# A change to a kernel

A Trainium2 kernel in raw Bass. Each change is traced through the code before it is run; then its result is given, and at the end why.

## The inputs

From the reference program:

~~~python
kernel_name = 'mk_conv_preact_d1_conv_nchw128_r2_c775bd'
_drawn_inputs = setup_inputs
def setup_inputs(seed: int=0):
    np.random.seed(seed)
    _w = jnp.asarray
    def _rec_inputs():
        import jax
        import jax.numpy as jnp
        _gk = jax.random.key(seed)
        x = -0.0002091 + 1 * jax.random.normal(jax.random.fold_in(_gk, 1), (32, 64, 56, 56), jnp.float32)
        return x
    x = _rec_inputs()
    def _L0_conv_setup():
        import jax, jax.numpy as jnp
        import numpy as np
        from jax import lax
        BN_EPS = 1e-05
        W_BITS = 8
        def quantize_weight(w, bits):
            qmax = 2.0 ** (bits - 1) - 1.0
            scale = jnp.max(jnp.abs(w)) / qmax
            wq = jnp.round(w / scale) * scale
            return w + lax.stop_gradient(wq - w)
        def conv3x3(x, w, b):
            y = lax.conv_general_dilated(x, w, window_strides=(1, 1), padding=((1, 1), (1, 1)), dimension_numbers=('NCHW', 'OIHW', 'NCHW'))
            return y + b[None, :, None, None]
        def batchnorm(x, gamma, beta):
            mu = jnp.mean(x, axis=(0, 2, 3), keepdims=True)
            var = jnp.var(x, axis=(0, 2, 3), keepdims=True)
            xhat = (x - mu) * lax.rsqrt(var + BN_EPS)
            return gamma[None, :, None, None] * xhat + beta[None, :, None, None]
        key = jax.random.key(seed)
        ks = jax.random.split(key, 5)
        N, C, H, W = (32, 64, 56, 56)
        x = jax.random.normal(ks[0], (N, C, H, W), dtype=jnp.float32)
        w1 = jax.random.normal(ks[1], (C, C, 3, 3), dtype=jnp.float32) * 0.05
        b1 = jax.random.normal(ks[2], (C,), dtype=jnp.float32) * 0.01
        w2 = jax.random.normal(ks[3], (C, C, 3, 3), dtype=jnp.float32) * 0.05
        b2 = jax.random.normal(ks[4], (C,), dtype=jnp.float32) * 0.01
        return {'x': x, 'w1': w1, 'b1': b1, 'gamma1': jnp.ones((C,), jnp.float32), 'beta1': jnp.zeros((C,), jnp.float32), 'w2': w2, 'b2': b2, 'gamma2': jnp.ones((C,), jnp.float32), 'beta2': jnp.zeros((C,), jnp.float32)}
    _L0_conv_all = _L0_conv_setup()
    _L0_conv_in = {k: v for k, v in _L0_conv_all.items() if k in ('w1', 'b1', 'gamma1', 'beta1', 'w2', 'b2', 'gamma2', 'beta2')}
    del _L0_conv_all
    return {'x': x, 'L0_conv_w1': _L0_conv_in['w1'], 'L0_conv_b1': _L0_conv_in['b1'], 'L0_conv_gamma1': _L0_conv_in['gamma1'], 'L0_conv_beta1': _L0_conv_in['beta1'], 'L0_conv_w2': _L0_conv_in['w2'], 'L0_conv_b2': _L0_conv_in['b2'], 'L0_conv_gamma2': _L0_conv_in['gamma2'], 'L0_conv_beta2': _L0_conv_in['beta2']}
def setup_inputs(seed=0):
    import zlib
    import numpy as np
    out = dict(_drawn_inputs(seed))
    spreads = {'L0_conv_gamma1': (1.0, 0.2),
     'L0_conv_beta1': (0.0, 0.1),
     'L0_conv_gamma2': (1.0, 0.2),
     'L0_conv_beta2': (0.0, 0.1)}
    factors = {}
    for name, (base, spread) in spreads.items():
        noise = np.random.default_rng([zlib.crc32(name.encode()), seed]).standard_normal(out[name].shape)
        drawn = base * np.exp(spread * noise) if base else spread * noise
        out[name] = jnp.asarray(drawn.astype(out[name].dtype))
    for name, factor in factors.items():
        out[name] = (out[name] * factor).astype(out[name].dtype)
    return out
~~~

## The kernel

This version passes the check below. Parts that the changes do not touch are left out, as marked.

~~~python
from contextlib import ExitStack
import concourse.bass as bass
from concourse import mybir
F32 = mybir.dt.float32
F16 = mybir.dt.float16
BF16 = mybir.dt.bfloat16
U32 = mybir.dt.uint32
ALU = mybir.AluOpType
ACT = mybir.ActivationFunctionType
AX = mybir.AxisListType
P = 128
BODY = 4
GN_EPS = 1e-5
BN_EPS = 1e-5
QMAX = 127.0
ROUND = 12582912.0
GN_SCALE = 512.0
BN_SCALE = 64.0
def conv_block_kernel(nc, x, w1, b1, g1, be1, w2, b2, g2, be2, out):
    NIMG, C, H, W = x.shape
    assert C == 64 and H % 2 == 0
    J = H // 2
    KB = J + 1
    WP = W + 2
    PIX = J * W
    ROWS_PER_BANK = 7
    NCH = J // ROWS_PER_BANK
    CH = ROWS_PER_BANK * W
    NPAIR = NCH // 2
    assert J % (2 * ROWS_PER_BANK) == 0 and NIMG % BODY == 0 and CH <= 512
    RES = 20
    SPILL = NIMG - RES
    assert RES % BODY == 0 and SPILL % BODY == 0 and SPILL <= RES - 2 * BODY + BODY
    GRP = 2
    with ExitStack() as ctx:
        def sb(name, shape, dt):
            return ctx.enter_context(nc.sbuf_tensor(name, shape, dt))
        def psum(name, shape, dt):
            return ctx.enter_context(nc.psum_tensor(name, shape, dt))
        def sem(name):
            return ctx.enter_context(nc.semaphore(name))
        y1_spill = nc.dram_tensor("y1_spill", [SPILL, P, PIX], F32, kind="Internal").ap()
        y2_spill = nc.dram_tensor("y2_spill", [SPILL, C, H, W], F32, kind="Internal").ap()
# ... lines 44 to 48 left out
        stage = sb("stage", [P, 2, J, W], F32)
        wmat = [sb(f"wmat{n}", [P, 3, 2, P], BF16) for n in (1, 2)]
        wraw = [sb(f"wraw{n}", [P, C * 9], F32) for n in (1, 2)]
# ... lines 52 to 55 left out
        par = sb("par", [P, 6], F32)
        wstat = sb("wstat", [P, 8], F32)
        qscale = sb("qscale", [P, 2], F32)
        evac_scale = sb("evac_scale", [P, 2], F32)
        pow2 = sb("pow2", [P, 2], F32)
        pabs = sb("pabs", [P, 2], F32)
# ... lines 62 to 83 left out
        params_loaded = sem("params_loaded")
        weights_loaded = [sem(f"weights_loaded{n}") for n in (1, 2)]
        masks_zeroed = sem("masks_zeroed")
        masks_made = sem("masks_made")
        pads_zeroed = sem("pads_zeroed")
        wprep = sem("wprep")
        absmax_ready = sem("absmax_ready")
        absmax_all = sem("absmax_all")
        quantised = sem("quantised")
        transposed = sem("transposed")
        wmat_ready = sem("wmat_ready")
        x_loaded = [sem(f"x_loaded{b}") for b in range(4)]
        gn_tuples = sem("gn_tuples")
        gn_step_a = sem("gn_step_a")
        gn_moments = sem("gn_moments")
        gn_combined = sem("gn_combined")
        gn_step_b = sem("gn_step_b")
        gn_copied = sem("gn_copied")
        gn_var_ready = sem("gn_var_ready")
        gn_sd_ready = sem("gn_sd_ready")
        gn_coef_ready = sem("gn_coef_ready")
        act_ready = [sem(f"act_ready{n}") for n in (1, 2)]
# ... lines 106 to 108 left out
        pair_evac = [[sem(f"pair_evac{n}_{p}") for p in range(2)] for n in (1, 2)]
        stage_read = [sem(f"stage_read{n}") for n in (1, 2)]
        stage_stored = [[sem(f"stage_stored{n}_{b}") for b in range(2)] for n in (1, 2)]
        bn_tuples = [sem(f"bn_tuples{n}") for n in (1, 2)]
        bn_step = [sem(f"bn_step{n}") for n in (1, 2)]
        bn_sums = [sem(f"bn_sums{n}") for n in (1, 2)]
# ... lines 115 to 126 left out
        out_stored = [sem(f"out_stored{b}") for b in range(4)]
        A1, B1, A2, B2 = (bn_w[:, n, c:c + 1] for n in (0, 1) for c in (10, 11))
        def odd_even(ap):
            return ap.rearrange("c (j h) w -> h c j w", h=2)
        def run_slots(eng, start, stop, body):
            n = (stop - start) // BODY
            if n >= 2 and (stop - start) % BODY == 0:
                with eng.Fori(0, n) as it:
                    for k in range(BODY):
                        body(it * BODY + (start + k), start + k)
            else:
                for i in range(start, stop):
                    body(i, i)
        def image_of(q, r):
            return q if r < SPILL else q + SPILL if r < RES else q - RES + SPILL
# ... lines 142 to 144 left out
        def _(sp):
            def load_x(j, r):
                b = r % 4
                if r >= 4:
                    sp.wait_ge(act_ready[0], j - 3)
                src = odd_even(x[j])
                sp.dma_start(xin[0:C, b, 1:KB, :], src[1]).then_inc(x_loaded[b], 16)
                sp.dma_start(xin[C:P, b, 0:J, :], src[0]).then_inc(x_loaded[b], 16)
            load_x(0, 0)
            for h in range(2):
                sp.dma_start(wraw[0][C * h:C * h + C, :], w1.rearrange("o i a b -> o (i a b)")).then_inc(weights_loaded[0], 16)
            load_x(1, 1)
            for col, v in enumerate((b1, g1, be1, b2, g2, be2)):
                for h in range(2):
                    sp.dma_start(par[C * h:C * h + C, col:col + 1], v.rearrange("(c a) -> c a", a=1)).then_inc(params_loaded, 16)
            for h in range(2):
                sp.dma_start(wraw[1][C * h:C * h + C, :], w2.rearrange("o i a b -> o (i a b)")).then_inc(weights_loaded[1], 16)
            for j in range(2, 5):
                load_x(j, j)
            def pass1(i, r):
                if r + 5 < NIMG:
                    load_x(i + 5, r + 5)
                b = r % 2
                sp.wait_ge(pair_evac[0][1], i + 1)
                done = stage_stored[0][b]
                if r < SPILL:
                    for h in range(2):
                        sp.dma_start(y1_spill[i, C * h:C * h + C, :],
                                     stage[C * h:C * h + C, b].rearrange("p j w -> p (j w)")).then_inc(done, 16)
                else:
                    base = (i - SPILL) * KB
                    sp.dma_start(slots_sb[0:C, bass.ds(base + 1, J), :], stage[C:P, b]).then_inc(done, 16)
                    sp.dma_start(slots_sb[C:P, bass.ds(base, J), :], stage[0:C, b]).then_inc(done, 16)
            run_slots(sp, 0, SPILL, pass1)
            run_slots(sp, SPILL, NIMG - 2 * BODY, pass1)
            run_slots(sp, NIMG - 2 * BODY, NIMG - BODY, pass1)
            run_slots(sp, NIMG - BODY, NIMG, pass1)
            for b in range(2):
                sp.wait_ge(stage_stored[0][b], 16 * NIMG)
            def load_y1(p, r):
                b = r % 4
                base = (p - RES) * KB
                img = p - RES
                sp.dma_start(slots_sb[0:C, bass.ds(base + 1, J), :],
                             y1_spill[img, C:P, :].rearrange("p (j w) -> p j w", w=W)).then_inc(y1_loaded[b], 16)
                sp.dma_start(slots_sb[C:P, bass.ds(base, J), :],
                             y1_spill[img, 0:C, :].rearrange("p (j w) -> p j w", w=W)).then_inc(y1_loaded[b], 16)
            def load_x3(q, r, img):
                b = r % 4
                if r >= 4:
                    sp.wait_ge(out_ready, q - 3)
                src = x[img].rearrange("c (h r) w -> h c r w", h=2)
                for h in range(2):
                    sp.dma_start(xin[C * h:C * h + C, b, 0:J, :], src[h]).then_inc(x3_loaded[b], 16)
            def pass2(i, r):
                if RES <= r + 4 < NIMG:
                    sp.wait_ge(act_ready[1], i + 1)
                    load_y1(i + 4, r + 4)
                b = r % 2
                sp.wait_ge(pair_evac[1][1], i + 1)
                done = stage_stored[1][b]
                if r < SPILL:
                    dst = odd_even(y2_spill[i])
                    for h in range(2):
                        for part in range(2):
                            sp.dma_start(dst[h][:, part * J // 2:(part + 1) * J // 2, :],
                                         stage[C * h:C * h + C, b, part * J // 2:(part + 1) * J // 2]).then_inc(done, 16)
                else:
                    base = (i if r < RES else i - RES) * KB
                    for h in range(2):
                        for part in range(2):
                            sp.dma_start(
                                slots_sb[C * part:C * part + C, bass.ds(base + h, J // 2, 2), :],
                                stage[C * h:C * h + C, b, part * J // 2:(part + 1) * J // 2]).then_inc(done, 16)
            run_slots(sp, 0, SPILL, pass2)
            run_slots(sp, SPILL, RES - BODY, pass2)
            run_slots(sp, RES - BODY, RES, pass2)
            sp.wait_ge(act_ready[0], NIMG)
            for q in range(4):
                load_x3(q, q, q)
            run_slots(sp, RES, NIMG - BODY, pass2)
            run_slots(sp, NIMG - BODY, NIMG, pass2)
            for b in range(2):
                sp.wait_ge(stage_stored[1][b], 32 * NIMG)
            def store_out(q, r):
                sp.wait_ge(out_ready, q + 1)
                dst = out[image_of(q, r)].rearrange("c (h r) w -> h c r w", h=2)
                for h in range(2):
                    sp.dma_start(dst[h], ubuf[r % 4][C * h:C * h + C]).then_inc(out_stored[r % 4], 16)
            def pass3(q, r):
                n, m = q + 4, r + 4
                load_x3(n, m, image_of(n, m))
                if m >= RES:
                    for h in range(2):
                        sp.dma_start(slots_sb[C * h:C * h + C, bass.ds((n - RES) * KB, J), :],
                                     y2_spill[n - RES].rearrange("c (h r) w -> h c r w", h=2)[h]).then_inc(y2_loaded[m % 4], 16)
                store_out(q, r)
            for start, stop in ((0, SPILL - 4), (SPILL - 4, SPILL), (SPILL, RES - 4), (RES - 4, RES), (RES, NIMG - 4)):
# ... lines 243 to 245 left out
            for b in range(4):
                sp.wait_ge(out_stored[b], 8 * NIMG)
        @block.gpsimd
        def _(pool):
            nc.gpsimd.memset(ident[:, :], 0.0).then_inc(masks_zeroed, 1)
            nc.gpsimd.memset(gn_avg[:, :], 0.0).then_inc(masks_zeroed, 1)
            nc.gpsimd.memset(bn_avg[:, :], 0.0).then_inc(masks_zeroed, 1)
            zeroed = 0
            for n in range(2):
                for padding in (wpad[n][:, :, 0:5:4, :], hi[:, n, :, 0:WP:WP - 1], lo[:, n, :, 0:WP:WP - 1],
                                act[0:C, n, 0, :], act[C:P, n, KB - 1, :]):
                    if zeroed:
                        pool.wait_ge(pads_zeroed, zeroed)
                    nc.gpsimd.memset(padding, 0.0).then_inc(pads_zeroed, 1)
                    zeroed += 1
            pool.wait_ge(masks_zeroed, 3)
            made = 0
            def diagonal(m, pattern, base, fill):
                nonlocal made
                if made:
                    pool.wait_ge(masks_made, made)
                nc.gpsimd.affine_select(out=m, in_=m, compare_op=ALU.not_equal, fill=fill, base=base,
                                        pattern=pattern, channel_multiplier=1).then_inc(masks_made, 1)
                made += 1
            diagonal(ident[:, :], [[-1, C]], 0, 1.0)
            for other_half in (0, C, -C):
                for second in range(GRP):
                    diagonal(gn_avg[:, :].rearrange("p (h g e) -> p h g e", h=2, e=GRP),
                             [[-C, 2], [-GRP, C // GRP], [0, GRP]], other_half - second, 0.25)
                diagonal(bn_avg[:, :], [[-1, P]], other_half, 0.5 * BODY / NIMG)
            assert made == 10
            for n in range(2):
                pool.wait_ge(absmax_ready, n + 1)
                nc.gpsimd.partition_all_reduce(wstat[:, n + 2:n + 3], wstat[:, n:n + 1], P,
                                               bass.bass_isa.ReduceOp.max).then_inc(absmax_all, 1)
        @block.scalar
        def _(sc):
            def split_hi(ph, i, r):
                k = r % 2
                sc.wait_ge(act_ready[ph], i + 1)
                if r >= 2:
                    sc.wait_ge(pair_done[ph][1], i - 1)
                nc.scalar.copy(hi[:, k, :, 1:1 + W], act[:, k]).then_inc(hi_ready[ph], 1)
            def normalise(ph, i, r, rows, func, scale, bias):
                k = r % 2
                if r >= 2:
                    sc.wait_ge(lo_ready[ph], i - 1)
                nc.scalar.activation(act[:, k, 1:J, :], rows(0, P, 1, J), func, bias=bias(0, P), scale=scale(0, P))
                nc.scalar.activation(act[C:P, k, 0, :], rows(C, P, 0, 1), func, bias=bias(C, P), scale=scale(C, P))
                nc.scalar.activation(act[0:C, k, J, :], rows(0, C, J, KB), func, bias=bias(0, C),
                                     scale=scale(0, C)).then_inc(act_ready[ph], 1)
            def normalise_x(i, r):
                m = r % 2
                sc.wait_ge(gn_coef_ready, i + 2 - m)
                normalise(0, i, r, lambda a, b, k0, k1: xin[a:b, r % 4, k0:k1, :].rearrange("p k w -> p (k w)") if k1 - k0 == 1 else xin[a:b, r % 4, k0:k1, :],
                          ACT.Identity, lambda a, b: gn_s[a:b, m:m + 1], lambda a, b: gn_b[a:b, m:m + 1])
            def normalise_y1(i, r):
                if r >= RES:
                    sc.wait_ge(y1_loaded[r % 4], i * 8 + (32 - 8 * (r % 4) - 8 * RES))
                base = (i if r < RES else i - RES) * KB
                normalise(1, i, r, lambda a, b, k0, k1: slots_sb[a:b, bass.ds(base + k0, k1 - k0), :],
                          ACT.Relu, lambda a, b: A1[a:b, :], lambda a, b: B1[a:b, :])
            def evacuate(ph, i, r, p):
                b = r % 2
                if p == 0 and r >= 2:
                    sc.wait_ge(stage_stored[ph][b], (i - b) * (16 if ph == 0 else 32))
                    sc.wait_ge(stage_read[ph], i - 1)
                sc.wait_ge(pair_done[ph][p], i + 1)
                rows = 2 * ROWS_PER_BANK
                nc.scalar.activation(
                    stage[:, b, p * rows:(p + 1) * rows, :].rearrange("q (n j) w -> q n (j w)", n=2),
                    conv_ps[:, 2 * p:2 * p + 2, 0:CH], ACT.Identity, bias=par[:, 3 * ph:3 * ph + 1],
                    scale=evac_scale[:, ph:ph + 1]).then_inc(pair_evac[ph][p], 1)
            def gn_sqrt(i, r):
                sc.wait_ge(gn_var_ready, i + 4)
                nc.scalar.activation(gn_sd[:, :], gn_var[:, :], ACT.Sqrt).then_inc(gn_sd_ready, 2)
            def pass1(i, r):
                if r % 2 == 0 and r + 3 < NIMG:
                    gn_sqrt(i, r)
                if 0 <= r + 1 < NIMG:
                    split_hi(0, i + 1, r + 1)
                if r >= 0:
                    evacuate(0, i, r, 0)
                if r + 2 < NIMG:
                    normalise_x(i + 2, r + 2)
                if r >= 0:
                    evacuate(0, i, r, 1)
            sc.wait_ge(pads_zeroed, 10)
            sc.wait_ge(params_loaded, 12 * 16)
            sc.wait_ge(wmat_ready, 2)
            run_slots(sc, -2, 2, pass1)
            run_slots(sc, 2, NIMG - 2, pass1)
            run_slots(sc, NIMG - 2, NIMG, pass1)
            def bn_sqrt(ph):
                sc.wait_ge(bn_var_ready[ph], 1)
                nc.scalar.activation(bn_sd[:, ph:ph + 1], bn_w[:, ph, 3:4], ACT.Sqrt).then_inc(bn_sd_ready[ph], 1)
            bn_sqrt(0)
            sc.wait_ge(bn_coef_ready[0], 1)
            for b in range(2):
                sc.wait_ge(stage_stored[0][b], 16 * NIMG)
            def pass2(i, r):
                if 0 <= r + 1 < NIMG:
                    split_hi(1, i + 1, r + 1)
                if r >= 0:
                    evacuate(1, i, r, 0)
                if r + 2 < NIMG:
                    normalise_y1(i + 2, r + 2)
                if r >= 0:
                    evacuate(1, i, r, 1)
            run_slots(sc, -2, 2, pass2)
            run_slots(sc, 2, RES - 2, pass2)
            run_slots(sc, RES - 2, NIMG - 2, pass2)
            run_slots(sc, NIMG - 2, NIMG, pass2)
            bn_sqrt(1)
            sc.wait_ge(skip_coef, 2)
            for b in range(2):
                sc.wait_ge(stage_stored[1][b], 32 * NIMG)
            def pass3(q, r):
                sc.wait_ge(out_stored[r % 4], (q - r % 4) * 8)
                if r >= RES:
                    sc.wait_ge(y2_loaded[r % 4], q * 8 + (32 - 8 * (r % 4) - 8 * RES))
                base = (q if r < RES else q - RES) * KB
                img = image_of(q, r)
                nc.scalar.activation(ubuf[r % 4], slots_sb[:, bass.ds(base, J), :], ACT.Identity,
                                     bias=skip_b[:, bass.ds(img, 1)], scale=A2).then_inc(u_ready, 1)
            run_slots(sc, 0, SPILL, pass3)
            run_slots(sc, SPILL, RES, pass3)
            run_slots(sc, RES, NIMG, pass3)
        @block.vector
        def _(dve):
            steps = 0
            def setup_step(ins):
                nonlocal steps
                steps += 1
                ins.then_inc(wprep, 1)
                dve.wait_ge(wprep, steps)
            for n in range(2):
                dve.wait_ge(weights_loaded[n], 32)
                nc.vector.tensor_reduce(wstat[:, n:n + 1], wraw[n][:, :], AX.X, ALU.max,
                                        apply_absolute_value=True).then_inc(absmax_ready, 1)
            dve.wait_ge(params_loaded, 12 * 16)
            setup_step(nc.vector.tensor_reduce(pabs[:, 0:1], par[:, 1:3], AX.X, ALU.add, apply_absolute_value=True))
            setup_step(nc.vector.tensor_scalar(pabs[:, 1:2].bitcast(U32), pabs[:, 0:1].bitcast(U32), 0x7F800000, None, ALU.bitwise_and))
            setup_step(nc.vector.tensor_scalar(pow2[:, 0:1], pabs[:, 1:2], 2.0 ** -60, None, ALU.max))
            setup_step(nc.vector.reciprocal(pabs[:, 0:1], pow2[:, 0:1]))
            setup_step(nc.vector.tensor_scalar(pow2[:, 1:2], pabs[:, 0:1], BN_SCALE, None, ALU.mult))
            dve.wait_ge(pads_zeroed, 10)
            for n in range(2):
                dve.wait_ge(absmax_all, n + 1)
                setup_step(nc.vector.tensor_scalar(qscale[:, n:n + 1], wstat[:, n + 2:n + 3], 1.0 / QMAX, None, ALU.mult))
                setup_step(nc.vector.reciprocal(wstat[:, n + 4:n + 5], qscale[:, n:n + 1]))
                setup_step(nc.vector.tensor_scalar(wraw[n][0:C, :], wraw[n][0:C, :], wstat[0:C, n + 4:n + 5], ROUND, ALU.mult, ALU.add))
                nc.vector.tensor_scalar(
                    wpad[n][:, :, 1:4, :].rearrange("o kx ky i -> o i ky kx"),
                    wraw[n][0:C, :].rearrange("o (i ky kx) -> o i ky kx", ky=3, kx=3), ROUND, None,
                    ALU.subtract).then_inc(quantised, 1)
                setup_step(nc.vector.tensor_scalar(evac_scale[:, n:n + 1], qscale[:, n:n + 1],
                                                   1.0 / (GN_SCALE, BN_SCALE)[n], None, ALU.mult))
                dve.wait_ge(transposed, n + 1)
                if n == 0:
                    nc.vector.tensor_copy(wmat[0][:, :, :, :], wt_ps[0][:, :, :, :]).then_inc(wmat_ready, 1)
                else:
                    nc.vector.tensor_scalar(wmat[1][:, :, :, :], wt_ps[1][:, :, :, :], pow2[:, 0:1], None,
                                            ALU.mult).then_inc(wmat_ready, 1)
            def gn_stats(i, r):
                b, m = r % 4, r % 2
                dve.wait_ge(x_loaded[b], i * 8 + (32 - 8 * b))
                if m == 0:
                    dve.wait_ge(gn_moments, i)
                third = (J - 1) // 3
                for t in range(3):
                    nc.vector.bn_stats(gn_tup[:, m, t, :], xin[:, b, 1 + t * third:1 + (t + 1) * third, :].rearrange("p k w -> p (k w)"))
                nc.vector.bn_stats(gn_tup[C:P, m, 3, :], xin[C:P, b, 0, :])
                nc.vector.bn_stats(gn_tup[0:C, m, 3, :], xin[0:C, b, J, :]).then_inc(gn_tuples, 1)
            A_STEPS = 2
            def gn_chain_a_waits(i, r):
                dve.wait_ge(gn_tuples, i + 1)
                dve.wait_ge(gn_combined, i - 1)
            def gn_chain_a(i, r):
                for m in range(2):
                    ins = nc.vector.bn_aggr(gn_mv[:, m, :], gn_tup[:, m].rearrange("p a b -> p (a b)"))
                ins.then_inc(gn_step_a, 1)
                dve.wait_ge(gn_step_a, i)
                nc.vector.tensor_tensor(gn_sq[:, :], gn_mv[:, :, 0], gn_mv[:, :, 0], ALU.mult).then_inc(gn_step_a, 1)
                dve.wait_ge(gn_step_a, i + 1)
                nc.vector.tensor_tensor(gn_mv[:, :, 1], gn_mv[:, :, 1], gn_sq[:, :], ALU.add).then_inc(gn_moments, 2)
            B1_STEPS, B2_STEPS = 3, 7
            def chain(semaphore, base):
                n = 0
                def step(ins):
                    nonlocal n
                    n += 1
                    ins.then_inc(semaphore, 1)
                    dve.wait_ge(semaphore, base + n)
                return step
            def gn_chain_b1(i, r):
                step = chain(gn_step_b, (i + 2) * 5)
                dve.wait_ge(gn_combined, i + 4)
                dve.wait_ge(act_ready[0], i + 2)
                step(nc.vector.tensor_copy(gn_g[:, :, :].rearrange("p a b -> p (a b)"), stat_ps[:, 0:4]))
                step(nc.vector.tensor_tensor(gn_tmp[:, 0, :], gn_g[:, :, 0], gn_g[:, :, 0], ALU.mult))
                step(nc.vector.tensor_tensor(gn_tmp[:, 1, :], gn_g[:, :, 1], gn_tmp[:, 0, :], ALU.subtract))
                nc.vector.tensor_scalar(gn_var[:, :], gn_tmp[:, 1, :], 0.0, GN_EPS, ALU.max, ALU.add).then_inc(gn_var_ready, 2)
            def gn_chain_b2(i, r):
                step = chain(gn_step_b, (i + 2) * 5 + B1_STEPS)
                dve.wait_ge(gn_sd_ready, i + 4)
                step(nc.vector.reciprocal(gn_tmp[:, 2, :], gn_sd[:, :]))
                step(nc.vector.tensor_tensor(gn_tmp[:, 0, :], gn_tmp[:, 2, :], gn_tmp[:, 2, :], ALU.mult))
                step(nc.vector.tensor_tensor(gn_tmp[:, 1, :], gn_tmp[:, 0, :], gn_var[:, :], ALU.mult))
                step(nc.vector.tensor_scalar(gn_tmp[:, 3, :], gn_tmp[:, 1, :], -0.5 * GN_SCALE, 1.5 * GN_SCALE, ALU.mult, ALU.add))
                step(nc.vector.tensor_tensor(gn_s[:, :], gn_tmp[:, 3, :], gn_tmp[:, 2, :], ALU.mult))
                step(nc.vector.scalar_tensor_tensor(out=gn_b[:, :], in0=gn_g[:, :, 0], scalar=-1.0, in1=gn_s[:, :],
                                                    op0=ALU.mult, op1=ALU.mult))
                step(nc.vector.tensor_copy(gn_s_all[:, bass.ds(i + 2, 2)], gn_s[:, :]))
                nc.vector.tensor_copy(gn_b_all[:, bass.ds(i + 2, 2)], gn_b[:, :]).then_inc(gn_coef_ready, 2)
            def split_lo(ph, i, r):
                k = r % 2
                dve.wait_ge(hi_ready[ph], i + 1)
                nc.vector.tensor_tensor(lo[:, k, :, 1:1 + W], act[:, k], hi[:, k, :, 1:1 + W], ALU.subtract).then_inc(lo_ready[ph], 1)
            def bn_stats(ph, i, r, p):
                dve.wait_ge(pair_evac[ph][p], i + 1)
                if r % BODY == 0 and p == 0:
                    dve.wait_ge(bn_sums[ph], i)
                rows = ROWS_PER_BANK
                for c in range(2 * p, 2 * p + 2):
                    ins = nc.vector.bn_stats(bn_tup[:, (r % BODY) * NCH + c, :],
                                             stage[:, r % 2, c * rows:(c + 1) * rows, :].rearrange("q j w -> q (j w)"))
                if p == NPAIR - 1:
                    ins.then_inc(stage_read[ph], 1)
            def bn_accumulate(ph, i, r):
                step = chain(bn_step[ph], i - (BODY - 1) + 1)
                dve.wait_ge(bn_sums[ph], i - (BODY - 1))
                dve.wait_ge(stage_read[ph], i + 1)
                nc.vector.memset(bn_sq[:, :], 0.0).then_inc(bn_step[ph], 1)
                step(nc.vector.bn_aggr(bn_mv[:, :], bn_tup[:, :, :].rearrange("p a b -> p (a b)")))
                step(nc.vector.tensor_tensor(bn_sq[:, :], bn_mv[:, 0:1], bn_mv[:, 0:1], ALU.mult))
                step(nc.vector.tensor_tensor(bn_mv[:, 1:2], bn_mv[:, 1:2], bn_sq[:, :], ALU.add))
                nc.vector.tensor_tensor(bn_acc[ph][:, :], bn_acc[ph][:, :], bn_mv[:, :], ALU.add).then_inc(bn_sums[ph], BODY)
            def bn_coefficients(ph):
                step = chain(bn_chain[ph], 0)
                v = lambda c: bn_w[:, ph, c:c + 1]
                gamma, beta = par[:, 3 * ph + 1:3 * ph + 2], par[:, 3 * ph + 2:3 * ph + 3]
                dve.wait_ge(bn_combined[ph], 1)
                step(nc.vector.tensor_copy(bn_w[:, ph, 0:2], stat_ps[:, 0:2]))
                step(nc.vector.tensor_tensor(v(2), v(0), v(0), ALU.mult))
                step(nc.vector.tensor_tensor(v(4), v(1), v(2), ALU.subtract))
                nc.vector.tensor_scalar(v(3), v(4), 0.0, BN_EPS, ALU.max, ALU.add).then_inc(bn_var_ready[ph], 1)
                dve.wait_ge(bn_sd_ready[ph], 1)
                step(nc.vector.reciprocal(v(5), bn_sd[:, ph:ph + 1]))
                step(nc.vector.tensor_tensor(v(6), v(5), v(5), ALU.mult))
                step(nc.vector.tensor_tensor(v(7), v(6), v(3), ALU.mult))
                step(nc.vector.tensor_scalar(v(8), v(7), -0.5, 1.5, ALU.mult, ALU.add))
                step(nc.vector.tensor_tensor(v(9), v(8), v(5), ALU.mult))
                step(nc.vector.tensor_tensor(v(6), v(9), gamma, ALU.mult))
                step(nc.vector.tensor_tensor(v(7), v(0), v(6), ALU.mult))
                step(nc.vector.tensor_tensor(v(8), beta, v(7), ALU.subtract))
                if ph == 0:
                    step(nc.vector.tensor_tensor(v(10), v(6), pow2[:, 1:2], ALU.mult))
                    nc.vector.tensor_tensor(v(11), v(8), pow2[:, 1:2], ALU.mult).then_inc(bn_coef_ready[ph], 1)
                else:
                    step(nc.vector.tensor_copy(v(10), v(6)))
                    nc.vector.tensor_scalar(skip_s[:, :], gn_s_all[:, :], 1.0 / GN_SCALE, None, ALU.mult).then_inc(skip_coef, 1)
                    nc.vector.tensor_scalar(skip_b[:, :], gn_b_all[:, :], 1.0 / GN_SCALE, v(8), ALU.mult, ALU.add).then_inc(skip_coef, 1)
            def pass1(i, r):
                if r % 2 == 0 and r + 3 < NIMG and r >= -2:
                    gn_chain_b1(i, r)
                if r >= -2 and 0 <= r + 1 < NIMG:
                    split_lo(0, i + 1, r + 1)
                if r % 2 == 0 and r + 3 < NIMG and r >= -2:
                    gn_chain_b2(i, r)
                if r + 4 < NIMG:
                    gn_stats(i + 4, r + 4)
                if r % 2 == 1 and r + 4 < NIMG:
                    gn_chain_a_waits(i + 4, r + 4)
                if r >= 0:
                    bn_stats(0, i, r, 0)
                if r % 2 == 1 and r + 4 < NIMG:
                    gn_chain_a(i + 4, r + 4)
                if r >= 0:
                    bn_stats(0, i, r, 1)
                    if r % BODY == BODY - 1:
                        bn_accumulate(0, i, r)
            for n in range(2):
                setup_step(nc.vector.memset(bn_acc[n][:, :], 0.0))
            run_slots(dve, -4, 0, pass1)
            run_slots(dve, 0, NIMG - BODY, pass1)
            run_slots(dve, NIMG - BODY, NIMG, pass1)
            bn_coefficients(0)
            def pass2(i, r):
                if 0 <= r + 1 < NIMG:
                    split_lo(1, i + 1, r + 1)
                if r >= 0:
                    bn_stats(1, i, r, 0)
                    bn_stats(1, i, r, 1)
                    if r % BODY == BODY - 1:
                        bn_accumulate(1, i, r)
            run_slots(dve, -1, 0, pass2)
            run_slots(dve, 0, NIMG - BODY, pass2)
            run_slots(dve, NIMG - BODY, NIMG, pass2)
            bn_coefficients(1)
            dve.wait_ge(skip_coef, 2)
            def pass3(q, r):
                img = image_of(q, r)
                u, xs = ubuf[r % 4], xin[:, r % 4, 0:J, :]
                dve.wait_ge(x3_loaded[r % 4], q * 8 + (32 - 8 * (r % 4)))
                dve.wait_ge(u_ready, q + 1)
                nc.vector.scalar_tensor_tensor(out=u, in0=xs, scalar=skip_s[:, bass.ds(img, 1)], in1=u,
                                               op0=ALU.mult, op1=ALU.add).then_inc(sum_ready, 1)
                dve.wait_ge(sum_ready, q + 1)
                nc.vector.scalar_tensor_tensor(out=u, in0=u, scalar=0.0, in1=xs,
                                               op0=ALU.max, op1=ALU.add).then_inc(out_ready, 1)
            run_slots(dve, 0, SPILL, pass3)
            run_slots(dve, SPILL, RES, pass3)
            run_slots(dve, RES, NIMG, pass3)
        @block.tensor
        def _(pe):
            pe.wait_ge(masks_made, 10)
            for n in range(2):
                pe.wait_ge(quantised, n + 1)
                for kx in range(3):
                    for pair, o, ky in ((0, 0, 1), (0, 1, 0), (1, 0, 3), (1, 1, 2)):
                        mm = nc.tensor.transpose(wt_ps[n][:, kx, pair, o * C:(o + 1) * C],
                                                 wpad[n][:, kx, ky:ky + 2, :].rearrange("o a i -> o (a i)"), ident[:, :])
                mm.then_inc(transposed, 1)
            def gn_combine(i, r):
                pe.wait_ge(gn_moments, i + 4)
                pe.wait_ge(gn_var_ready, i + 2)
                nc.tensor.matmul(stat_ps[:, 0:4], gn_avg[:, :], gn_mv[:, :, :].rearrange("p a b -> p (a b)"),
                                 start=True, stop=True).then_inc(gn_combined, 2)
            def conv(ph, i, r):
                k = r % 2
                pe.wait_ge(hi_ready[ph], i + 1)
                pe.wait_ge(lo_ready[ph], i + 1)
                for p in range(NPAIR):
                    pe.wait_ge(pair_evac[ph][p], i)
                    for kx in range(3):
                        for pair in range(2):
                            for part in (hi, lo):
                                for c in range(2 * p, 2 * p + 2):
                                    k0 = c * ROWS_PER_BANK + pair
                                    first = kx == 0 and pair == 0 and part is hi
                                    last = kx == 2 and pair == 1 and part is lo
                                    mm = nc.tensor.matmul(conv_ps[:, c, 0:CH], wmat[ph][:, kx, pair, :],
                                                          part[:, k, k0:k0 + ROWS_PER_BANK, kx:kx + W],
                                                          start=first, stop=last)
                    mm.then_inc(pair_done[ph][p], 1)
            def pass1(i, r):
                if r % 2 == 0 and r + 3 < NIMG:
                    gn_combine(i, r)
                if r >= 0:
                    conv(0, i, r)
            pe.wait_ge(wmat_ready, 2)
            run_slots(pe, -2, 0, pass1)
            run_slots(pe, 0, NIMG - BODY, pass1)
            run_slots(pe, NIMG - BODY, NIMG, pass1)
            def bn_combine(ph):
                pe.wait_ge(bn_sums[ph], NIMG)
                nc.tensor.matmul(stat_ps[:, 0:2], bn_avg[:, :], bn_acc[ph][:, :], start=True, stop=True).then_inc(bn_combined[ph], 1)
            bn_combine(0)
            run_slots(pe, 0, NIMG, lambda i, r: conv(1, i, r))
            bn_combine(1)
_INS = ['x', 'L0_conv_w1', 'L0_conv_b1', 'L0_conv_gamma1', 'L0_conv_beta1',
        'L0_conv_w2', 'L0_conv_b2', 'L0_conv_gamma2', 'L0_conv_beta2']
def kernel(**inputs):
    import numpy as _np
    import concourse.bacc as _bacc
# ... lines 612 to 615 left out
    for name in _INS:
        a = _np.ascontiguousarray(inputs[name])
        arrays[f"in_{name}_dram"] = a
        args.append(nc.dram_tensor(f"in_{name}_dram", a.shape, _mybir.dt.from_np(a.dtype), kind="ExternalInput").ap())
    shape = inputs["x"].shape
    args.append(nc.dram_tensor("out_0_dram", shape, _mybir.dt.float32, kind="ExternalOutput").ap())
# ... lines 622 to 625 left out
~~~

## The check

Each version is built for the chip and then run in the instruction-level simulator with its race detector on. The run must end, and the outputs must be finite and agree with the reference within bounds. A version can fail by a data race, a semaphore race, a deadlock, NaN or inf, wrong values, a read of memory that it has not written, or a refusal by the build. The simulator fills memory that was never written with NaN and refuses most reads of bytes that still belong to an earlier tile.

## Change 1, to the kernel above

~~~diff
--- before.py
+++ after.py
@@ -92,6 +92,7 @@
         quantised = sem("quantised")
         transposed = sem("transposed")
         wmat_ready = sem("wmat_ready")
+        evac_scale_ready = sem("evac_scale_ready")
         x_loaded = [sem(f"x_loaded{b}") for b in range(4)]
         gn_tuples = sem("gn_tuples")
         gn_step_a = sem("gn_step_a")
@@ -150,16 +151,16 @@
                 src = odd_even(x[j])
                 sp.dma_start(xin[0:C, b, 1:KB, :], src[1]).then_inc(x_loaded[b], 16)
                 sp.dma_start(xin[C:P, b, 0:J, :], src[0]).then_inc(x_loaded[b], 16)
-            load_x(0, 0)
             for h in range(2):
                 sp.dma_start(wraw[0][C * h:C * h + C, :], w1.rearrange("o i a b -> o (i a b)")).then_inc(weights_loaded[0], 16)
-            load_x(1, 1)
+            for j in range(3):
+                load_x(j, j)
             for col, v in enumerate((b1, g1, be1, b2, g2, be2)):
                 for h in range(2):
                     sp.dma_start(par[C * h:C * h + C, col:col + 1], v.rearrange("(c a) -> c a", a=1)).then_inc(params_loaded, 16)
             for h in range(2):
                 sp.dma_start(wraw[1][C * h:C * h + C, :], w2.rearrange("o i a b -> o (i a b)")).then_inc(weights_loaded[1], 16)
-            for j in range(2, 5):
+            for j in range(3, 5):
                 load_x(j, j)
             def pass1(i, r):
                 if r + 5 < NIMG:
@@ -175,7 +176,8 @@
                     base = (i - SPILL) * KB
                     sp.dma_start(slots_sb[0:C, bass.ds(base + 1, J), :], stage[C:P, b]).then_inc(done, 16)
                     sp.dma_start(slots_sb[C:P, bass.ds(base, J), :], stage[0:C, b]).then_inc(done, 16)
-            run_slots(sp, 0, SPILL, pass1)
+            run_slots(sp, 0, BODY, pass1)
+            run_slots(sp, BODY, SPILL, pass1)
             run_slots(sp, SPILL, NIMG - 2 * BODY, pass1)
             run_slots(sp, NIMG - 2 * BODY, NIMG - BODY, pass1)
             run_slots(sp, NIMG - BODY, NIMG, pass1)
@@ -302,6 +304,8 @@
             def normalise_y1(i, r):
                 if r >= RES:
                     sc.wait_ge(y1_loaded[r % 4], i * 8 + (32 - 8 * (r % 4) - 8 * RES))
+                else:
+                    sc.wait_ge(stage_stored[0][r % 2], (i - r % 2) * 16 + (16 * SPILL + 32))
                 base = (i if r < RES else i - RES) * KB
                 normalise(1, i, r, lambda a, b, k0, k1: slots_sb[a:b, bass.ds(base + k0, k1 - k0), :],
                           ACT.Relu, lambda a, b: A1[a:b, :], lambda a, b: B1[a:b, :])
@@ -310,6 +314,8 @@
                 if p == 0 and r >= 2:
                     sc.wait_ge(stage_stored[ph][b], (i - b) * (16 if ph == 0 else 32))
                     sc.wait_ge(stage_read[ph], i - 1)
+                if p == 0 and r < 2 and ph == 1:
+                    sc.wait_ge(stage_stored[0][b], 16 * NIMG)
                 sc.wait_ge(pair_done[ph][p], i + 1)
                 rows = 2 * ROWS_PER_BANK
                 nc.scalar.activation(
@@ -320,10 +326,10 @@
                 sc.wait_ge(gn_var_ready, i + 4)
                 nc.scalar.activation(gn_sd[:, :], gn_var[:, :], ACT.Sqrt).then_inc(gn_sd_ready, 2)
             def pass1(i, r):
+                if 0 <= r + 1 < NIMG:
+                    split_hi(0, i + 1, r + 1)
                 if r % 2 == 0 and r + 3 < NIMG:
                     gn_sqrt(i, r)
-                if 0 <= r + 1 < NIMG:
-                    split_hi(0, i + 1, r + 1)
                 if r >= 0:
                     evacuate(0, i, r, 0)
                 if r + 2 < NIMG:
@@ -331,9 +337,10 @@
                 if r >= 0:
                     evacuate(0, i, r, 1)
             sc.wait_ge(pads_zeroed, 10)
+            run_slots(sc, -2, 0, pass1)
             sc.wait_ge(params_loaded, 12 * 16)
-            sc.wait_ge(wmat_ready, 2)
-            run_slots(sc, -2, 2, pass1)
+            sc.wait_ge(evac_scale_ready, 1)
+            run_slots(sc, 0, 2, pass1)
             run_slots(sc, 2, NIMG - 2, pass1)
             run_slots(sc, NIMG - 2, NIMG, pass1)
             def bn_sqrt(ph):
@@ -341,8 +348,7 @@
                 nc.scalar.activation(bn_sd[:, ph:ph + 1], bn_w[:, ph, 3:4], ACT.Sqrt).then_inc(bn_sd_ready[ph], 1)
             bn_sqrt(0)
             sc.wait_ge(bn_coef_ready[0], 1)
-            for b in range(2):
-                sc.wait_ge(stage_stored[0][b], 16 * NIMG)
+            sc.wait_ge(evac_scale_ready, 2)
             def pass2(i, r):
                 if 0 <= r + 1 < NIMG:
                     split_hi(1, i + 1, r + 1)
@@ -358,17 +364,21 @@
             run_slots(sc, NIMG - 2, NIMG, pass2)
             bn_sqrt(1)
             sc.wait_ge(skip_coef, 2)
-            for b in range(2):
-                sc.wait_ge(stage_stored[1][b], 32 * NIMG)
             def pass3(q, r):
-                sc.wait_ge(out_stored[r % 4], (q - r % 4) * 8)
+                if r >= 4:
+                    sc.wait_ge(out_stored[r % 4], (q - r % 4) * 8)
                 if r >= RES:
                     sc.wait_ge(y2_loaded[r % 4], q * 8 + (32 - 8 * (r % 4) - 8 * RES))
+                if r < SPILL:
+                    sc.wait_ge(stage_stored[1][r % 2], (q - r % 2) * 32 + (32 * RES + 64))
+                if r == 2 or r == 3:
+                    sc.wait_ge(stage_stored[1][r % 2], 32 * NIMG)
                 base = (q if r < RES else q - RES) * KB
                 img = image_of(q, r)
                 nc.scalar.activation(ubuf[r % 4], slots_sb[:, bass.ds(base, J), :], ACT.Identity,
                                      bias=skip_b[:, bass.ds(img, 1)], scale=A2).then_inc(u_ready, 1)
-            run_slots(sc, 0, SPILL, pass3)
+            run_slots(sc, 0, BODY, pass3)
+            run_slots(sc, BODY, SPILL, pass3)
             run_slots(sc, SPILL, RES, pass3)
             run_slots(sc, RES, NIMG, pass3)
         @block.vector
@@ -379,28 +389,32 @@
                 steps += 1
                 ins.then_inc(wprep, 1)
                 dve.wait_ge(wprep, steps)
-            for n in range(2):
+            def weight_absmax(n):
                 dve.wait_ge(weights_loaded[n], 32)
                 nc.vector.tensor_reduce(wstat[:, n:n + 1], wraw[n][:, :], AX.X, ALU.max,
                                         apply_absolute_value=True).then_inc(absmax_ready, 1)
-            dve.wait_ge(params_loaded, 12 * 16)
-            setup_step(nc.vector.tensor_reduce(pabs[:, 0:1], par[:, 1:3], AX.X, ALU.add, apply_absolute_value=True))
-            setup_step(nc.vector.tensor_scalar(pabs[:, 1:2].bitcast(U32), pabs[:, 0:1].bitcast(U32), 0x7F800000, None, ALU.bitwise_and))
-            setup_step(nc.vector.tensor_scalar(pow2[:, 0:1], pabs[:, 1:2], 2.0 ** -60, None, ALU.max))
-            setup_step(nc.vector.reciprocal(pabs[:, 0:1], pow2[:, 0:1]))
-            setup_step(nc.vector.tensor_scalar(pow2[:, 1:2], pabs[:, 0:1], BN_SCALE, None, ALU.mult))
-            dve.wait_ge(pads_zeroed, 10)
-            for n in range(2):
+            def quantise(n):
                 dve.wait_ge(absmax_all, n + 1)
                 setup_step(nc.vector.tensor_scalar(qscale[:, n:n + 1], wstat[:, n + 2:n + 3], 1.0 / QMAX, None, ALU.mult))
                 setup_step(nc.vector.reciprocal(wstat[:, n + 4:n + 5], qscale[:, n:n + 1]))
-                setup_step(nc.vector.tensor_scalar(wraw[n][0:C, :], wraw[n][0:C, :], wstat[0:C, n + 4:n + 5], ROUND, ALU.mult, ALU.add))
+                setup_step(nc.vector.tensor_scalar(wraw[n][0:C, :], wraw[n][0:C, :], wstat[0:C, n + 4:n + 5], ROUND,
+                                                   ALU.mult, ALU.add))
+                dve.wait_ge(pads_zeroed, 10)
                 nc.vector.tensor_scalar(
                     wpad[n][:, :, 1:4, :].rearrange("o kx ky i -> o i ky kx"),
                     wraw[n][0:C, :].rearrange("o (i ky kx) -> o i ky kx", ky=3, kx=3), ROUND, None,
                     ALU.subtract).then_inc(quantised, 1)
-                setup_step(nc.vector.tensor_scalar(evac_scale[:, n:n + 1], qscale[:, n:n + 1],
-                                                   1.0 / (GN_SCALE, BN_SCALE)[n], None, ALU.mult))
+                nc.vector.tensor_scalar(evac_scale[:, n:n + 1], qscale[:, n:n + 1],
+                                        1.0 / (GN_SCALE, BN_SCALE)[n], None, ALU.mult).then_inc(evac_scale_ready, 1)
+            def power_of_two():
+                dve.wait_ge(params_loaded, 12 * 16)
+                setup_step(nc.vector.tensor_reduce(pabs[:, 0:1], par[:, 1:3], AX.X, ALU.add, apply_absolute_value=True))
+                setup_step(nc.vector.tensor_scalar(pabs[:, 1:2].bitcast(U32), pabs[:, 0:1].bitcast(U32), 0x7F800000, None,
+                                                   ALU.bitwise_and))
+                setup_step(nc.vector.tensor_scalar(pow2[:, 0:1], pabs[:, 1:2], 2.0 ** -60, None, ALU.max))
+                setup_step(nc.vector.reciprocal(pabs[:, 0:1], pow2[:, 0:1]))
+                setup_step(nc.vector.tensor_scalar(pow2[:, 1:2], pabs[:, 0:1], BN_SCALE, None, ALU.mult))
+            def weight_matrices(n):
                 dve.wait_ge(transposed, n + 1)
                 if n == 0:
                     nc.vector.tensor_copy(wmat[0][:, :, :, :], wt_ps[0][:, :, :, :]).then_inc(wmat_ready, 1)
@@ -410,7 +424,7 @@
             def gn_stats(i, r):
                 b, m = r % 4, r % 2
                 dve.wait_ge(x_loaded[b], i * 8 + (32 - 8 * b))
-                if m == 0:
+                if m == 0 and r >= 2:
                     dve.wait_ge(gn_moments, i)
                 third = (J - 1) // 3
                 for t in range(3):
@@ -420,7 +434,8 @@
             A_STEPS = 2
             def gn_chain_a_waits(i, r):
                 dve.wait_ge(gn_tuples, i + 1)
-                dve.wait_ge(gn_combined, i - 1)
+                if r >= 3:
+                    dve.wait_ge(gn_combined, i - 1)
             def gn_chain_a(i, r):
                 for m in range(2):
                     ins = nc.vector.bn_aggr(gn_mv[:, m, :], gn_tup[:, m].rearrange("p a b -> p (a b)"))
@@ -441,7 +456,8 @@
             def gn_chain_b1(i, r):
                 step = chain(gn_step_b, (i + 2) * 5)
                 dve.wait_ge(gn_combined, i + 4)
-                dve.wait_ge(act_ready[0], i + 2)
+                if r >= 0:
+                    dve.wait_ge(act_ready[0], i + 2)
                 step(nc.vector.tensor_copy(gn_g[:, :, :].rearrange("p a b -> p (a b)"), stat_ps[:, 0:4]))
                 step(nc.vector.tensor_tensor(gn_tmp[:, 0, :], gn_g[:, :, 0], gn_g[:, :, 0], ALU.mult))
                 step(nc.vector.tensor_tensor(gn_tmp[:, 1, :], gn_g[:, :, 1], gn_tmp[:, 0, :], ALU.subtract))
@@ -464,7 +480,7 @@
                 nc.vector.tensor_tensor(lo[:, k, :, 1:1 + W], act[:, k], hi[:, k, :, 1:1 + W], ALU.subtract).then_inc(lo_ready[ph], 1)
             def bn_stats(ph, i, r, p):
                 dve.wait_ge(pair_evac[ph][p], i + 1)
-                if r % BODY == 0 and p == 0:
+                if r % BODY == 0 and p == 0 and r >= BODY:
                     dve.wait_ge(bn_sums[ph], i)
                 rows = ROWS_PER_BANK
                 for c in range(2 * p, 2 * p + 2):
@@ -474,7 +490,8 @@
                     ins.then_inc(stage_read[ph], 1)
             def bn_accumulate(ph, i, r):
                 step = chain(bn_step[ph], i - (BODY - 1) + 1)
-                dve.wait_ge(bn_sums[ph], i - (BODY - 1))
+                if r >= BODY:
+                    dve.wait_ge(bn_sums[ph], i - (BODY - 1))
                 dve.wait_ge(stage_read[ph], i + 1)
                 nc.vector.memset(bn_sq[:, :], 0.0).then_inc(bn_step[ph], 1)
                 step(nc.vector.bn_aggr(bn_mv[:, :], bn_tup[:, :, :].rearrange("p a b -> p (a b)")))
@@ -527,8 +544,18 @@
                         bn_accumulate(0, i, r)
             for n in range(2):
                 setup_step(nc.vector.memset(bn_acc[n][:, :], 0.0))
-            run_slots(dve, -4, 0, pass1)
-            run_slots(dve, 0, NIMG - BODY, pass1)
+            weight_absmax(0)
+            run_slots(dve, -4, -3, pass1)
+            quantise(0)
+            weight_matrices(0)
+            run_slots(dve, -3, 1, pass1)
+            weight_absmax(1)
+            power_of_two()
+            run_slots(dve, 1, 2, pass1)
+            quantise(1)
+            weight_matrices(1)
+            run_slots(dve, 2, BODY, pass1)
+            run_slots(dve, BODY, NIMG - BODY, pass1)
             run_slots(dve, NIMG - BODY, NIMG, pass1)
             bn_coefficients(0)
             def pass2(i, r):
@@ -540,7 +567,8 @@
                     if r % BODY == BODY - 1:
                         bn_accumulate(1, i, r)
             run_slots(dve, -1, 0, pass2)
-            run_slots(dve, 0, NIMG - BODY, pass2)
+            run_slots(dve, 0, BODY, pass2)
+            run_slots(dve, BODY, NIMG - BODY, pass2)
             run_slots(dve, NIMG - BODY, NIMG, pass2)
             bn_coefficients(1)
             dve.wait_ge(skip_coef, 2)
@@ -560,16 +588,18 @@
         @block.tensor
         def _(pe):
             pe.wait_ge(masks_made, 10)
-            for n in range(2):
+            def weight_transposes(n):
                 pe.wait_ge(quantised, n + 1)
                 for kx in range(3):
                     for pair, o, ky in ((0, 0, 1), (0, 1, 0), (1, 0, 3), (1, 1, 2)):
                         mm = nc.tensor.transpose(wt_ps[n][:, kx, pair, o * C:(o + 1) * C],
                                                  wpad[n][:, kx, ky:ky + 2, :].rearrange("o a i -> o (a i)"), ident[:, :])
                 mm.then_inc(transposed, 1)
+            weight_transposes(0)
             def gn_combine(i, r):
                 pe.wait_ge(gn_moments, i + 4)
-                pe.wait_ge(gn_var_ready, i + 2)
+                if r >= 0:
+                    pe.wait_ge(gn_var_ready, i + 2)
                 nc.tensor.matmul(stat_ps[:, 0:4], gn_avg[:, :], gn_mv[:, :, :].rearrange("p a b -> p (a b)"),
                                  start=True, stop=True).then_inc(gn_combined, 2)
             def conv(ph, i, r):
@@ -577,7 +607,8 @@
                 pe.wait_ge(hi_ready[ph], i + 1)
                 pe.wait_ge(lo_ready[ph], i + 1)
                 for p in range(NPAIR):
-                    pe.wait_ge(pair_evac[ph][p], i)
+                    if r >= 1:
+                        pe.wait_ge(pair_evac[ph][p], i)
                     for kx in range(3):
                         for pair in range(2):
                             for part in (hi, lo):
@@ -594,15 +625,20 @@
                     gn_combine(i, r)
                 if r >= 0:
                     conv(0, i, r)
-            pe.wait_ge(wmat_ready, 2)
             run_slots(pe, -2, 0, pass1)
-            run_slots(pe, 0, NIMG - BODY, pass1)
+            pe.wait_ge(wmat_ready, 1)
+            run_slots(pe, 0, 2, pass1)
+            weight_transposes(1)
+            run_slots(pe, 2, BODY, pass1)
+            run_slots(pe, BODY, NIMG - BODY, pass1)
             run_slots(pe, NIMG - BODY, NIMG, pass1)
             def bn_combine(ph):
                 pe.wait_ge(bn_sums[ph], NIMG)
                 nc.tensor.matmul(stat_ps[:, 0:2], bn_avg[:, :], bn_acc[ph][:, :], start=True, stop=True).then_inc(bn_combined[ph], 1)
             bn_combine(0)
-            run_slots(pe, 0, NIMG, lambda i, r: conv(1, i, r))
+            pe.wait_ge(wmat_ready, 2)
+            run_slots(pe, 0, BODY, lambda i, r: conv(1, i, r))
+            run_slots(pe, BODY, NIMG, lambda i, r: conv(1, i, r))
             bn_combine(1)
 _INS = ['x', 'L0_conv_w1', 'L0_conv_b1', 'L0_conv_gamma1', 'L0_conv_beta1',
         'L0_conv_w2', 'L0_conv_b2', 'L0_conv_gamma2', 'L0_conv_beta2']
~~~

### Trace

1. Hunks in order.
   - New semaphore `evac_scale_ready`.
   - SP: w1 loads go before x loads; load_x 0..2, params, w2, load_x 3..4. pass1 is split at BODY.
   - `normalise_y1`: r < RES waits per slot on `stage_stored[0]`.
   - `evacuate`: ph 1, r < 2 waits 16*NIMG.
   - ScalarE pass1: `split_hi` before `gn_sqrt`. Slots -2 and -1 run before the params wait; `evac_scale_ready` replaces `wmat_ready`.
   - The whole-phase waits before pass2 and pass3 are removed; pass3 gets per-slot waits.
   - VectorE: weight prep becomes functions interleaved with pass1. The evac_scale write no longer self-waits. Zero-valued waits are guarded by r.
   - PE: transposes split, `wmat_ready` waits 1 then 2, loops split at BODY.

2. SP order. `load_x(4, 4)` waits `act_ready[0] >= 1`. Normalise of image 0 needs x0, x1, gn stats, the average and the sqrt, none of which need later SP work. SP issues w2 before load_x(4), so nothing circular appears. In pass1 at r=0, `load_x(5)` waits act_ready >= 2. ScalarE normalises 1 in slot -1, before its params wait. Closed.

3. VectorE startup. `run_slots(dve, -4, -3, pass1)` has n=0, so it runs i=-4: `gn_stats(0, 0)` waits x_loaded[0] >= 0+32. `quantise(0)` waits absmax_all >= 1. The pool waits absmax_ready >= 1, incremented by `weight_absmax(0)`. `pads_zeroed` comes from the pool before that. The scaled write to wraw is a setup_step and is waited. PE runs `weight_transposes(0)` after quantised 1, then `weight_matrices(0)` waits transposed >= 1. PE does not need VectorE in between. No cycle.

4. Slots -3..0: (1-(-3))=4, n=1, so they are unrolled.
   - Slot -3: r%2==1 in Python for -3. gn_stats(1), then chain_a_waits: gn_tuples >= 2, no combined wait for r=1; chain_a(1): gn_step_a base waits i=1, then 2. moments becomes 2.
   - Slot -2: b1 with step base 0, waits gn_combined >= 2. PE slot -2 waits moments >= 2 and gives combined 2. b1 gives gn_var_ready 2, ScalarE waits i+4=2. split_lo is not run (r+1=-1). b2 follows. coef is 2.
   - The step count per pair: b1 has 3, b2 has 7, total 10 per two images; base (i+2)*5 gives 0, 10, 20. Matches.

5. ScalarE slots -2..0: slot -2 gives gn_sqrt, normalise_x(0). Slot -1: split_hi(0), normalise_x(1) with coef wait 1+2-1=2. Slot 0 now does `split_hi(0, 1, 1)` before `gn_sqrt(0, 0)`. split_hi waits act_ready >= 2, met by slot -1. At slot r, split_hi(r+1) with r+1>=2 waits `pair_done[0][1] >= i`, i.e. conv of image r-1 done. Conv r-1 needs `pair_evac[0][1] >= r-1` (through image r-2), done in ScalarE slot r-2, plus lo(r-1). VectorE's split_lo(r-1) is in its slot r-2. So gn_sqrt(r) now waits for conv r-1.

6. Does VectorE or PE block on gn_sqrt in a cycle? VectorE slot r even: b1(r) waits gn_combined >= r+4; PE gn_combine(r) precedes conv(r), after conv(r-1). b1 waits act_ready >= r+2, which ScalarE produced in slot r-1. VectorE then split_lo(r+1), waiting hi_ready >= r+2 from ScalarE's split_hi(r+1), which is before gn_sqrt. Then b2 waits gn_sd_ready. ScalarE gn_sqrt waits gn_var_ready from b1. Conv r-1 on PE needs lo(r-1) and evac of r-2 pair 1: both in earlier slots. PE gn_combine(r) waits moments >= r+4 from VectorE slot r-1. No cycle.

7. ScalarE `evac_scale_ready >= 1` before slot 0: written in quantise(0) before slot -3. par is read by evacuate after the params wait. Slots -2 and -1 touch xin, gn_s, act, hi: no par. The hi and act pads are covered by pads_zeroed 10.

8. VectorE slot 0: bn_stats(0) waits pair_evac[0][0] >= 1, needing PE conv(0), which needs `wmat_ready >= 1` from weight_matrices(0). After slot 0: `weight_absmax(1)` waits weights_loaded[1] >= 32; SP issued w2 early. `power_of_two` waits params. Slot 1 then quantise(1) waits absmax_all 2, weight_matrices(1) waits transposed 2. PE does this after conv(0) and conv(1). Conv(1) needs lo(1) from VectorE slot 0, hi(1), and pair_evac >= 1. Evac of 1 on ScalarE slot 1 is after split_hi(2), which needs pair_done[1] >= 1. PE conv(1) finishes pair 1 on `pair_evac[0][1] >= 1`, ScalarE slot 0's end. In slot 0 ScalarE waits gn_coef for normalise_x(2): coef >= 4 from VectorE b2 in slot 0. Fine.

9. Slot 1 on VectorE needs split_lo(2) with hi_ready >= 3, and bn_stats(1). All precede quantise(1). PE transposes after conv(1), and its only VectorE demand there is `quantised >= 2`, from quantise(1). PE loops: (2-0)=2, n=0, straight. `run_slots(pe, 2, BODY)` two slots straight.

10. PSUM sharing: are wt_ps[1] and conv_ps or stat_ps on the same bank? Their allocation lies in omitted lines 62-83. wt_ps is [P or 128, 3, 2, 128]; as BF16 or F32 one such tensor is 768 elements per partition, 3072 bytes in F32 or 1536 in BF16. conv_ps is 4 banks, stat_ps one bank; two F32 wt_ps would be four banks each pair, total 4+1+4=9 banks, over eight; in BF16 it is 4+1+2=7. As F32 transposes with ident of [64,64] the dtype is unseen; the passing version allocates them somehow. If they alias conv_ps through views, then the early conv(0) would overwrite wt_ps[1], and transposes(1) after conv(1) would hit conv_ps while ScalarE still evacuates. The line is omitted; separate tensors are what `wt_ps[n]` reads as. BF16 would suit quantised integers up to 127.

11. Transposes clear their bank's bits. wt_ps[1] placed after conv(1) has closed groups, and conv(2) starts with start=True. Harmless if banks are separate.

12. SBUF sharing: could wraw, wpad or stat scratch alias slots_sb or others? In the new order wraw[1] is live until slot 1's end. The first slots_sb write is at r=SPILL=12 in SP pass1. ubuf is presumably a view of other buffers (`ubuf[r % 4]` is a list), declared in left-out lines 142 to 144; it may overlay `stage`, `act`, `hi` or `lo`. This bears on pass3.

13. evac_scale write without a self-wait: its input qscale was waited. n=1's write of a different column while evacuate reads column 0; ScalarE waits evac_scale_ready 2 before pass2. `evac_scale` columns differ, so bytes do not overlap. wstat likewise: pool writes column 3 while VectorE uses others. VectorE weight_matrices(0) reads wt_ps only.

14. pow2 is read by weight_matrices(1): setup_step waits cover it. pow2[:,1:2] too. ScalarE's semaphore wprep is only VectorE's. The bn_acc memsets come first, steps 1,2; `nonlocal` count is continuous, and no Fori repeats setup_step.

15. normalise_y1, r < RES: slot r holds image SPILL+r, stage buffer parity (12+r)%2=r%2. DMAs on parity b complete after image index 12+r at: count of images of parity ≤ 12+r is (12+r-b)/2+1, times 32: 16*(12+r-b)+32. The code says (i-b)*16+192+32: equal. r=19 gives 288+224=512=16*32. Full. Is the wait exact on partial sums? Two images on one parity are serialised, since evacuate of r+2 waits stored. So the counts up to the waited value hold no later image's increments. Good.

16. For ph 1 evacuate r<2 waits 512 on stage_stored[0][b]: the last pass1 image of parity b stored before stage is overwritten. Also bn_stats reads of stage in phase 0: bn_sqrt(0) waits after bn_coefficients, ordered through bn_sums to NIMG.

17. normalise_y1 at r >= RES: slot i-RES was refilled by SP after both stage_stored[0] totals and act_ready[1]. Transitive order remains. act writes at pass2 r<2: earlier `lo_ready[0]`, hi reads by PE for phase 0 are ordered via bn_coef_ready chain: bn_sums NIMG requires all evacs, all convs. hi written at split_hi(1,0) likewise fine.

18. Evacuate r >= 2 in ph 1: `(i - b) * 32`: two images gives 64 per parity-image (4 DMAs at 16). At r=2: 64. Fine. SP's y2 store to slots_sb at r>=12, slot r-? base i for r<RES: slot 12 overwritten after pair_evac, after act_ready? ScalarE normalises i+2 before evacuate(i,1), so reads of slot i are done. For r=RES+, slots 0..11 after y1 normalise: pair_evac[1][1] >= i+1 follows it.

19. pass3: r < SPILL reads slot q = y2 of image RES+q. Images RES+q on parity q%2 complete at 64*((20+q-b)/2+1)=32*(20+q-b)+64. Code: (q-b)*32+640+64. Equal. q=11: 320+704=1024=32*32, full. For r in 12..19 slots hold image r, earlier on each parity, after the full wait at r=2,3 and since ScalarE order. Good.

20. At r=2,3 the wait for 1024 covers ubuf overlaying stage: presumably ubuf[2], ubuf[3] are stage[:,0], stage[:,1], ubuf[0,1] overlay act or other memory. If ubuf[2] were stage[:,0], r=2 parity 0 waits stage_stored[1][0]: matching. If ubuf[0]/[1] were stage, q=0,1 would race with stores of images 30, 31; the explicit choice of r==2/3 fits the layout but the lines are unseen. hi/lo/act readers are finished by skip_coef.

21. y2_loaded for r >= RES: SP refills slots 0.. after `store_out`? In SP pass3(q), m=q+4>=RES loads slot n-RES, whose reading by ScalarE at q'=n-RES is before. q=16 loads slot 0; SP already waited out_ready >= 16. Unchanged.
   Does x3's load of xin in pass2 conflict? act_ready[0] NIMG wait unchanged.

22. Detector view of the Fori split: run_slots(dve,BODY,NIMG-BODY) gives 24/4=6 trips, PE same; SP 4..12: 2 trips; ScalarE pass3 4..12: 2 trips; `out_stored[r%4]` wait (q-r%4)*8: q=4 gives 32. At r<4 the removed wait was 0. In `bn_accumulate`, `if r >= BODY` with traced r: in Fori, r is start+k: 4+3=7. Good. First group r=3 waits 0 formerly. In gn_chain_b1, r>=0 guard: r=-2 wait was 0. gn_stats r>=2: r=0 only dropped. gn_combine r=-2 wait 0. conv r>=1 guard: run_slots(pe,0,BODY) has n=1, unrolled; r=0 wait was 0, and i≥1 keep it. For bn_stats r>=BODY: slot 0 dropped only, and VectorE's next loop starts at 4. Phase 1 `run_slots(dve, 0, BODY)` also unrolled. PE loop in phase 1, BODY..NIMG: 28/4=7 trips.

23. Queue reuse of stat_ps: gn_combine(r) overwrites stat_ps after gn_var_ready >= r+2, kept. bn_combine(0) after bn_sums.

24. Moved gn read: gn_chain_b1 at r=-2 writes gn_g first time; act_ready guard not needed since gn_s is unread. gn_chain_a_waits at r=1: gn_mv unread before. Its b1 at r=0 waits act_ready >= 2, protecting gn_s. Closed.

25. Finding: counts, orders and waits all close in the printed lines. The riskiest access is ubuf[0] and ubuf[1] written in pass3 while stage stores are in flight; the `r == 2 or r == 3` line marks which ubufs share stage. Second is wt_ps[1] in live PSUM next to conv_ps, placement unseen. The forecast is a pass.

Verdict before the run: it passes the check (chance of passing: 80 in 100).

### Result

The version passed the check.

## Why change 1 passed

A near version failed with a data race:

~~~text
RaceCondition: Single-core race (core 0)
WRITE(stage) without proper synchronization with prior op READ(stage) that updates stage_stored1_0 to 512, but this WRITE only waited on stage_stored1_0 >= 480. The prior op is SDMA packets on HWDGE queue of SP (qSPDynamicHW) engines 0,1,2,3,4,5,6,7,8,9,10,11,12,13,14,15 (#141 on engine 0).
Prior Instruction I-406 :  SP DMACopy out=[dt.float32@slots_sb_set+2107952:[[32480, 64], [1, 1568]]] in=[dt.float32@stage_set:[[3136, 64], [1, 1568]]] queue=qSPDynamicHW mode=Copy oob_is_err=True cce_op=AluOpType.bypass single_packet=False ant_dge_precooked=False  update:S[stage_stored1_0]+=16
[cut]
~~~

From that version to this one:

~~~diff
--- before.py
+++ after.py
@@ -315,4 +315,6 @@
                     sc.wait_ge(stage_stored[ph][b], (i - b) * (16 if ph == 0 else 32))
                     sc.wait_ge(stage_read[ph], i - 1)
+                if p == 0 and r < 2 and ph == 1:
+                    sc.wait_ge(stage_stored[0][b], 16 * NIMG)
                 sc.wait_ge(pair_done[ph][p], i + 1)
                 rows = 2 * ROWS_PER_BANK
~~~

The easiest place to break is the start of phase 1. The change removes the loop before ScalarE's `pass2` that waited `stage_stored[0][b]` for `16 * NIMG` = 512. `evacuate(1, 0, 0, 0)` then overwrites `stage[:, 0]`, which SP's DMAs for pass1 image 30 may still be reading.

ScalarE's strongest earlier wait is from `evacuate(0, 30, ...)`: (30 - 0) * 16 = 480, which covers images up to 28. The new `normalise_y1` waits for slots 0 and 1 are both 224, so they add nothing. The `r >= 2` wait does not run for r = 0 or 1.

The message shows exactly this: `stage_stored1_0` is `stage_stored[0][0]`, the DMA brings it to 512, and the write had waited for only 480. The destination offset 2107952 is 64 * 32480 + 522 * 56. With 522 = 18 * 29, that is image 30 going to slot 18, upper half. The two versions differ only by `if p == 0 and r < 2 and ph == 1:` and its wait for `16 * NIMG`. It restores 512 for each parity just before the first overwrite.

The rule comes from the message: an engine's write must be ordered after the completion of the DMA that reads the same bytes, as here by a wait for the value that the reading DMA posts. The Trainium skill's DMA page agrees that only the full count shows that a DMA has landed.

On a chip. No chip run of this version is shown, and a pass in the simulator leaves that open.

The trace in hindsight. The forecast was right. Step 16 decided it: ph 1, r < 2 waits 512 before stage is overwritten. It did not note that the inherited wait is only 480, and step 25 ranked `ubuf` as riskier.

Step 19 is false twice. "slot q = y2 of image RES+q": RES+q is the pass2 position, and the image is q, as `image_of` gives. "slots hold image r" for 12..19: the image is r + 12. The thresholds in that step count positions and stay right, up to 1024. Step 20 makes the same slip: its "stores of images 30, 31" are those of pass2 positions 30 and 31, which are images 10 and 11.

Steps 10, 12 and 20 rested on left-out allocations. The pass shows that this layout raised no error in the simulator, but does not reveal the placement of `ubuf` or `wt_ps`.

To carry over. When a whole-phase wait for outgoing DMAs is replaced by per-slot waits, check the first reuse of each buffer half in the next phase against the final count of the previous phase's semaphore, since guards such as `r >= 2` skip exactly those slots.
